# A change to a kernel

A Trainium2 kernel in raw Bass. Each change is traced through the code before it is run; then its result is given, and at the end why.

## The inputs

The reference program's inputs, by name, type and shape:

~~~text
x: float32 [16, 256, 128]
ctx_1024: float32 [16, 64, 128]
fside_BxSxS2_0: float32 [16, 256, 64]
mask_BxS2_ik0: int32 [16, 64]
mask_1x1xSxS2_ik0: int32 [1, 1, 256, 64]
mask_SxS2_bk1: bool [256, 64]
mask_BxS2_bf0: bool [16, 64]
g_xattn: float32 [4]
g_ffn: float32 [4]
L0_xattn_Wq_w: float32 [128, 128]
L0_xattn_Wq_b: float32 [128]
L0_xattn_Wk_w: float32 [128, 128]
L0_xattn_Wk_b: float32 [128]
L0_xattn_Wv_w: float32 [128, 128]
L0_xattn_Wv_b: float32 [128]
L0_xattn_Wo_w: float32 [128, 128]
L0_xattn_Wo_b: float32 [128]
L0_ffn_gate_w: float32 [8, 128]
L0_ffn_W1: float32 [8, 128, 512]
L0_ffn_b1: float32 [8, 512]
L0_ffn_W2: float32 [8, 512, 128]
L0_ffn_b2: float32 [8, 128]
L0_ffn_sW1: float32 [128, 512]
L0_ffn_sb1: float32 [512]
L0_ffn_sW2: float32 [512, 128]
L0_ffn_sb2: float32 [128]
L1_xattn_w_q: float32 [128, 128]
L1_xattn_b_q: float32 [128]
L1_xattn_w_k: float32 [128, 128]
L1_xattn_b_k: float32 [128]
L1_xattn_w_v: float32 [128, 128]
L1_xattn_b_v: float32 [128]
L1_xattn_w_o: float32 [128, 128]
L1_xattn_b_o: float32 [128]
L1_ffn_weight: float32 [128, 128]
L2_xattn_Wq: float32 [128, 128]
L2_xattn_bq: float32 [128]
L2_xattn_Wk: float32 [128, 128]
L2_xattn_bk: float32 [128]
L2_xattn_Wv: float32 [128, 128]
L2_xattn_bv: float32 [128]
L2_xattn_Wo: float32 [128, 128]
L2_xattn_bo: float32 [128]
L2_ffn_w_gate: float32 [128, 16]
L2_ffn_w_noise: float32 [128, 16]
L2_ffn_W1: float32 [16, 128, 256]
L2_ffn_b1: float32 [16, 256]
L2_ffn_W2: float32 [16, 256, 128]
L2_ffn_b2: float32 [16, 128]
L3_xattn_Wq: float32 [128, 128]
L3_xattn_bq: float32 [128]
L3_xattn_Wk: float32 [128, 128]
L3_xattn_bk: float32 [128]
L3_xattn_Wv: float32 [128, 128]
L3_xattn_bv: float32 [128]
L3_xattn_Wo: float32 [128, 128]
L3_xattn_bo: float32 [128]
L3_ffn_switch_w: float32 [128, 8]
L3_ffn_switch_b: float32 [8]
L3_ffn_w1: float32 [8, 128, 512]
L3_ffn_b1: float32 [8, 512]
L3_ffn_w2: float32 [8, 512, 128]
L3_ffn_b2: float32 [8, 128]
~~~

## The kernel

This version passes the check below. Parts that the changes do not touch are left out, as marked.

~~~python
from contextlib import ExitStack
import numpy as np
import concourse.bass as bass
from concourse import mybir
ALU = mybir.AluOpType
ACT = mybir.ActivationFunctionType
AXX = mybir.AxisListType.X
AXXY = mybir.AxisListType.XY
F32 = mybir.dt.float32
I32 = mybir.dt.int32
U32 = mybir.dt.uint32
U8 = mybir.dt.uint8
P = 128
B, S, SK, D = 16, 256, 64, 128
NH, DK = 16, 8
NT = B * S // P
CH = 4
NC = NT // CH
CT = CH * P
QT = S // P
GH = 4
NG = NH // GH
NP = NH // 2
LAYERS = 4
# ... lines 25 to 27 left out
HALF = tuple(c * HT + E0 - 1 for c in CHOICES)
GROUPS = tuple(2 * -(-tiles // CH) for tiles in HALF)
# ... lines 30 to 38 left out
NB = (LAYERS - 1) * B
# ... lines 40 to 44 left out
AHEAD = 2
FIRST, FINAL = -4, NB + 6
# ... lines 47 to 57 left out
        self.scores, self.mx, self.sub, self.t, self.pT, self.o = scores, mx, sub, t, pT, o
# ... lines 59 to 61 left out
        self.dup, self.dact, self.dy, self.copied, self.xgt, self.xgT, self.ye, self.ix = dup, dact, dy, copied, xgt, xgT, ye, ix
# ... lines 63 to 68 left out
def build(nc, ins, out, sorted_x, sorted_y, sorted_z, token_y):
    ctx = ExitStack()
    with ctx:
# ... lines 72 to 80 left out
        ident = sb("ident", [P, P])
        hmask = sb("hmask", [P, GH, SK])
        wat = sb("wat", [P, LAYERS, 4, D])
# ... lines 84 to 87 left out
        bkm = sb("bkm", [P, LAYERS - 1, GH])
# ... lines 89 to 128 left out
        pT = sb("pT", [P, 2, NP, P])
# ... lines 130 to 168 left out
        xq = [kblk[:].rearrange("p s h k -> p (s h k)"), vblk[:].rearrange("p s a c -> p (s a c)")]
# ... lines 170 to 181 left out
        on = vraw[:].rearrange("p s d -> p (s d)")
# ... lines 183 to 189 left out
        lnd0, lnr0, lnb0, lnh0 = (sb(name, [P, NC // 2, CH]) for name in ("lnd0", "lnr0", "lnb0", "lnh0"))
        lnh = sb("lnh", [P, 2, CH])
        bvs = rden[:].rearrange("p s k -> p (s k)")
        psS = pb("psS", (P, NG, 512))
        psT = pb("psT")
        psM = pb("psM")
        psO = pb("psO", (P, 2, 512))
        psV, psB, psY = psO[:, 0, :], psO[:, 1, :], psM[:]
        moe_out = [psO, psS[:, 2:4, :]]
        ld = {n: sem("ld_" + n) for n in "x0 x1 first att0 ctx const attw mask ffn0 ffn1 ffn2 ffn3 gate zero blank".split()}
        def stages(prefix, steps, n):
            sems = {k: sem(f"{prefix}_{k}") for k in steps}
# ... lines 202 to 205 left out
        FF = [Stage(**stages(f"ffn{n}", dict.fromkeys(names.split(), 0), 1)[0])
# ... lines 207 to 215 left out
        s_t, s_pT, s_pv = sem("probs_turned"), sem("probs_turned_kept"), sem("values_weighted")
# ... lines 217 to 219 left out
        s_first, s_part, s_bn1, s_bnq, s_bnf = sem("first_inverse_stds"), sem("half_chunks_combined"), sem("stats_after_experts"), sem("stats_for_queries"), sem("stats_for_ffn")
        s_lnp, s_xn = sem("norm_steps"), sem("normed")
# ... lines 222 to 225 left out
        s_full, s_free = sem("shared_bank_filled"), sem("shared_bank_read")
        s_up, s_relu = sem("four_up"), sem("four_relu")
        s_one = sem("value_ones_preset")
        s_four = sem("four_setup")
# ... lines 230 to 235 left out
        s_sc, s_xl, s_st, s_ga = ([[sem(f"{name}{r}_{s}") for s in range(2)] for r in range(2)]
                                  for name in ("scatter", "sorted_load", "sorted_store", "fetch"))
        s_dev, s_nr, s_nt, s_nk = sem("ffn0_deviations"), sem("ffn0_normed"), sem("ffn0_turned"), sem("ffn0_kept")
# ... lines 239 to 249 left out
        def first_tile(r, g):
            n = GROUPS[r] // 2
            return g // n * HALF[r] + g % n * CH
# ... lines 253 to 255 left out
        def moe_sync(sp_):
# ... lines 257 to 261 left out
            def store(h, g, s, size=CH):
                sp_.wait_ge(*q.ye(h * n + g + 1))
                sp_.dma_start(sorted_y[h][bass.ds(g * CT, size * P), :].rearrange("(t p) d -> p t d", p=P), yb[:, s, 0:size * P].rearrange("p (t d) -> p t d", t=size)).then_inc(s_st[0][s], 16)
# ... lines 265 to 305 left out
        def _(sp_):
            sp_.dma_start(ident[:], ins["ident"]).then_inc(ld["first"], 16)
            for h in range(2):
                sp_.dma_start(x[:, h * HT:(h + 1) * HT, :], ins["x"][h * HT * P:(h + 1) * HT * P].rearrange("(t p) d -> p t d", p=P)).then_inc(ld[f"x{h}"], 16)
            sp_.dma_start(wat[:, 0], ins["wat"][0].rearrange("w i o -> i w o")).then_inc(ld["att0"], 16)
            sp_.dma_start(hmask[:], ins["hmask"]).then_inc(ld["first"], 16)
# ... lines 312 to 320 left out
            for l in range(1, LAYERS):
                sp_.dma_start(wat[:, l], ins["wat"][l].rearrange("w i o -> i w o")).then_inc(ld["attw"], 16)
# ... lines 323 to 354 left out
            if LAST > 7:
                sp_.wait_ge(s_pv, 2 * B * QT)
# ... lines 357 to 361 left out
            for c0, c1 in ((0, NC // 2), (NC // 2, NC // 2 + 2), (NC // 2 + 2, NC - 1), (NC - 1, NC)):
                sp_.wait_ge(*FF[3].x(c1))
# ... lines 364 to 400 left out
        def first_norm_scalar(act, evac_queries):
            q = LN[0]
            def normalise(c):
                t = c * CH + CH - 1
                nc.scalar.activation(xrows[:, t, :], x[:, t, :], ACT.Identity, bias=vr[:, 2, t:t + 1], scale=vr[:, 1, t:t + 1]).then_inc(q.xa.sem, 1)
            def evac(c):
                act.wait_ge(*q.xt(c + 1))
                nc.scalar.activation(xnT[:, c * CT:(c + 1) * CT], psO[:, c % 2, :], ACT.Copy).then_inc(q.xnT.sem, 1)
# ... lines 409 to 421 left out
        def first_norm_tensor(pe, queries, scores):
            q = LN[0]
            def chunk(c):
# ... lines 425 to 428 left out
                for t in range(CH):
                    mm = nc.tensor.transpose(psO[:, c % 2, t * P:(t + 1) * P], xrows[:, c * CH + t, :], ident[:])
# ... lines 431 to 438 left out
            for c in range(2, NC):
                chunk(c)
            pe.wait_ge(*q.xnT(NC))
        def units(unit, tail):
            for k in range(NT + tail):
# ... lines 444 to 453 stand in the diff
            if c > 1:
# ... lines 455 to 465 stand in the diff
                pe.wait_ge(s_nk, c)
            for t in range(CH):
                mm = nc.tensor.transpose(psT[:, t * P:(t + 1) * P], xrows[:, c * CH + t, :], ident[:])
            mm.then_inc(s_nt, 1)
        def keep_chunk(act, c):
            act.wait_ge(s_nt, c + 1)
            nc.scalar.activation(xnT[:, c * CT:(c + 1) * CT], psT[:, :], ACT.Copy).then_inc(s_nk, 1)
# ... lines 473 to 477 left out
        def known(k, low, high=NT + 2):
            return k is None or low <= k < high
        def att_tensor(pe, l):
            q = AT[l]
            def queries(b):
                nc.tensor.matmul(psM[:, 0:S], wat[:, l, 0, :], xnT[:, bass.ds(b * S, S)], start=True, stop=True).then_inc(q.qp.sem, 1)
            def keys_values(b, s):
                nc.tensor.matmul(psM[:, S:S + SK], wat[:, l, 1, :], ctxz[:, bass.ds(b * 2 * SK + SK, SK)], start=True, stop=True)
                for h in range(2):
                    at = S + SK + h * D // 2
# ... lines 488 to 501 stand in the diff
                    r = slice(32 * g, 32 * g + 32)
                    for qt in range(QT):
                        mm = nc.tensor.matmul(psS[:, g, qt * 256:qt * 256 + 256], qTs[r, s, qt * P:(qt + 1) * P],
                                              kblk[r, s, :, :].rearrange("p h k -> p (h k)"), start=True, stop=True)
                mm.then_inc(q.scores.sem, 1)
            def transpose_rows(u, j, h, first):
                if not first:
                    pe.wait_ge(*q.pT(2 * u + h))
                for i in range(4):
                    p = 4 * h + i
                    mm = nc.tensor.transpose(psT[:, i * P:(i + 1) * P], sp[:, j, :].rearrange("p (n a) -> p a n", a=NP)[:, p, :], ident[:])
                mm.then_inc(q.t.sem, 1)
            def times_values(u, s, qt, h):
                pe.wait_ge(*q.pT(2 * u + h + 1))
                for g in (2 * h, 2 * h + 1):
                    for pp in range(2):
                        a = 2 * g + pp
                        mm = nc.tensor.matmul(psO[32 * g:32 * g + 32, qt, 0:P], vblk[:, s, a, :], pT[:, qt, a, :],
                                              start=(pp == 0), stop=(pp == 1), tile_position=(0, 32 * g))
                if h:
                    mm.then_inc(q.o.sem, 1)
            def unit(u, b, s, qt, k):
                j = 2 * s + qt
# ... lines 525 to 533 stand in the diff
                if qt == 0 and known(k, 0, NT - 2 * QT):
                    pe.wait_ge(*q.vraw(b + 2))
                    pe.wait_ge(*q.qT(b + 2))
                    keys_values(b + 2, s)
                    queries(b + 2)
                if known(k, 1, NT + 1):
                    if known(k, 3):
                        pe.wait_ge(*q.x(u - 2))
                    pe.wait_ge(*q.vblk(b + qt))
                    times_values(u - 1, last_s, 1 - qt, 0)
                if known(k, 0, NT):
# ... lines 545 to 556 stand in the diff
                if k >= NT - 2 * QT:
                    router_logits(pe, k - (NT - 2 * QT))
                if qt == 0 and known(k, 0, NT - 2 * QT):
                    scores(b + 2, s, False)
            pe.wait_ge(s_vz, 1)
# ... lines 562 to 572 left out
        def att_scalar(act, l):
            q = AT[l]
            def evac_queries(b, s):
                act.wait_ge(*q.qp(b + 1))
                nc.scalar.activation(qTs[:, s, :], psM[:, 0:S], ACT.Identity, bias=bqk[:, l, 0:1]).then_inc(q.qT.sem, 1)
            def evac_keys_values(b, s, first):
                act.wait_ge(*q.kv(b + 1))
                nc.scalar.activation(kraw[:, s, :], psM[:, S:S + SK], ACT.Identity, bias=bqk[:, l, 1:2]).then_inc(q.kraw.sem, 1)
                if not first:
                    act.wait_ge(*q.vblk(b - 1))
                nc.scalar.activation(vraw[:, s, :], psM[:, S + SK:S + SK + D], ACT.Copy).then_inc(q.vraw.sem, 1)
# ... lines 584 to 586 left out
            def evac_rows(u, qt, h):
                act.wait_ge(*q.t(2 * u + h + 1))
                nc.scalar.activation(pT[:, qt, 4 * h:4 * h + 4, :].rearrange("p a q -> p (a q)"), psT[:, :], ACT.Copy).then_inc(q.pT.sem, 1)
            def output(u, qt):
                act.wait_ge(*q.o(u + 1))
                nc.scalar.activation(attnT[:, qt, :], psO[:, qt, 0:P], ACT.Copy).then_inc(q.attnT.sem, 1)
            def unit(u, b, s, qt, k):
                evac_rows(u, qt, 0)
                if qt == 0 and known(k, 0, NT - 2 * QT):
                    evac_queries(b + 2, s)
                    evac_keys_values(b + 2, s, False)
                evac_rows(u, qt, 1)
                if k:
                    output(u - 1, 1 - qt)
                if turned_at(k) is not None:
# ... lines 602 to 609 stand in the diff
            for b in range(2):
                evac_keys_values(b, b, True)
            first_norm_scalar(act, evac_queries)
            exp_rows(0, 0)
            exp_rows(1, 1)
# ... lines 615 to 618 left out
        def att_vector(dve, l):
            q = AT[l]
            def score_rows(u, b, j, first, early):
                qt = j % 2
                src = psS[:, :, qt * 256:(qt + 1) * 256]
                dve.wait_ge(*q.scores(b + 1))
                nc.vector.tensor_reduce(mx[:, j, :], src.rearrange("p g (h k) -> p k g h", h=GH), AXXY, ALU.max).then_inc(q.mx.sem, 1)
# ... lines 626 to 675 left out
        def att_gpsimd(pool, l):
            q = AT[l]
            def keys(b, s, early):
# ... lines 679 to 681 left out
                nc.gpsimd.tensor_tensor(kblk[:, s, :, :], kraw[:, s, :].rearrange("p (a k) -> p a k", a=1).broadcast_to([P, GH, SK]),
                                        hmask[:, :, :], ALU.mult).then_inc(q.kblk.sem, 1)
# ... lines 684 to 693 left out
            def scale(u, j):
# ... lines 695 to 733 left out
        def route_vector(dve, added):
# ... lines 735 to 772 left out
            many = tmp.rearrange("p t e -> p (t e)").rearrange("p (h e k) -> p h e k", h=2, e=E0)
# ... lines 774 to 820 left out
        def rank_tensor(pe, r):
# ... lines 822 to 824 left out
            nc.tensor.matmul(psT[:, NT * E0:2 * NT * E0], onesm[:, :], cnt, start=True, stop=True).then_inc(s_rank[r], 1)
        CHOSEN, RANKED = 5, 5 + 5 + 2 + 3 + 1 + 3
        SHIFTED = RANKED + 4 + 1
        def route_parts(dve, h):
# ... lines 829 to 841 left out
            def choose():
                dve.wait_ge(s_free, turn["logits", 2 * NC + (h + 1) * (NC // 2) - 1] + 1)
# ... lines 844 to 849 left out
            def rank():
# ... lines 851 to 853 left out
                dve.wait_ge(s_full, turn["rank", h] + 1)
# ... lines 855 to 858 left out
                nc.vector.tensor_tensor(cnt, ps[:, 0], upto[:, src, hh - 1:hh + HT - 1], ALU.add).then_inc(s_free, 1)
                many = tmp.rearrange("p t e -> p (t e)").rearrange("p (e k) -> p e k", e=E0)
# ... lines 861 to 863 left out
            def place_rows():
# ... lines 865 to 868 left out
                dve.wait_ge(s_free, turn["rank", h] + 1)
# ... lines 870 to 892 left out
        def shared_tensor(pe):
# ... lines 894 to 896 left out
            def up(c, blocks=range(nf)):
                pe.wait_ge(s_nk, c + 1)
                for f in blocks:
                    if c:
                        pe.wait_ge(*q.dact((c - 1) * nf + f + 1))
                    nc.tensor.matmul(psS[:, f, :], w1[:, E0, f * P:(f + 1) * P], xnT[:, c * CT:(c + 1) * CT], start=True, stop=True).then_inc(q.dup.sem, 1)
# ... lines 903 to 932 left out
        def shared_scalar(act):
# ... lines 934 to 936 left out
            for c in range(NC):
                s = c % 2
                for f in range(nf):
# ... lines 940 to 942 left out
                    nc.scalar.activation(hT[:, s, f, :], psS[:, f, :], ACT.Gelu, bias=b1[:, 0, E0, f:f + 1]).then_inc(q.dact.sem, 1)
# ... lines 944 to 950 left out
        def moe_tensor(pe, r, norm_of_last=None, logits_of_last=None, ranks_of_second=None):
# ... lines 952 to 966 left out
            def down(j, s, t):
                pe.wait_ge(*q.act(j + 1))
                bank = s
                if r and j >= first_tile(1, SINGLE):
                    bank = j % 2
                    pe.wait_ge(*q.ye(outputs_before(SINGLE) + max(j - 1 - first_tile(1, SINGLE), 0)))
                for f in range(nf):
                    mm = nc.tensor.matmul(moe_out[r][:, bank, t * P:(t + 1) * P], hs[:, j % 2, f, :], wcopy[:, j % 4, 1, f, :], start=(f == 0), stop=(f == nf - 1))
# ... lines 975 to 980 left out
            for g in range(GROUPS[r]):
                pe.wait_ge(*q.xgT(g + 1))
                for t in range(group_size(r, g)):
                    j = first_tile(r, g) + t
                    up(j, g % 2, t)
                    if last:
                        down(*last)
                    last = (j, g % 2, t)
                    if t == 0 and g > 1 and not (r and g >= SINGLE):
# ... lines 990 to 995 stand in the diff
                        logits_of_last(pe)
                    if r and j == RANK_TILE:
                        ranks_of_second(pe)
            down(*last)
        def moe_scalar(act, r, keep_last=None):
            q, nf = FF[3 * r], F0 // P
            func = ACT.Gelu if r == 0 else ACT.Gelu_apprx_tanh
            def evac_group(g):
                act.wait_ge(*q.xgt(g + 1))
                if g > 1:
                    act.wait_ge(*q.up(first_tile(r, g - 1)))
                nc.scalar.activation(xgT[:, g % 2, 0:group_size(r, g) * P], psT[:, 0:group_size(r, g) * P], ACT.Copy).then_inc(q.xgT.sem, 1)
            def gelu(j):
                act.wait_ge(*q.up(j + 1))
                if j > 1:
                    act.wait_ge(*q.y(j - 1))
                for f in range(nf):
                    op = nc.scalar.activation(hs[:, j % 2, f, :], psS[:, j % 2, f * P:(f + 1) * P], func, bias=b1copy[:, j % 4, f:f + 1])
                op.then_inc(q.act.sem, 1)
# ... lines 1015 to 1021 stand in the diff
                        evac_group(g + 1)
        def combine(dve, r, h, cc):
            q, nch = FF[3 * r], CHOICES[r]
            c = h * (NC // 2) + cc
# ... lines 1026 to 1037 left out
        def combine_last(dve, h, cc):
# ... lines 1039 to 1041 left out
            op.then_inc(FF[3].x.sem, 1)
        def moe_vector(dve, r, take_last=None, choose_second=None, rank_second=None, place_second=None, second_gates=None):
            l, nch = 3 * r, CHOICES[r]
            q = FF[l]
            def copy_weights(j):
# ... lines 1047 to 1051 left out
                if t == 0 and g > 1:
                    dve.wait_ge(*q.ye(outputs_before(g - 1) if r else g - 1))
# ... lines 1054 to 1057 left out
            def output_of_one(g, t):
                n = group_size(1, g)
                dve.wait_ge(*q.y(first_tile(1, g) + t + 1))
                if t == 0:
                    dve.wait_ge(*q.copied(first_tile(1, g) + n))
                    dve.wait_ge(s_ys[g % YS], scattered(g % YS, g))
                nc.vector.tensor_tensor(yslots[g % YS][:, t * P:(t + 1) * P], moe_out[1][:, (first_tile(1, g) + t) % 2, t * P:(t + 1) * P], b2copy[:, g % 2, t, :], ALU.add).then_inc(q.ye.sem, 1)
            def outputs(g):
                s, n = g % 2, group_size(r, g)
                dve.wait_ge(*q.y(first_tile(r, g) + n))
                dve.wait_ge(*q.copied(first_tile(r, g) + n))
                if r:
                    if g >= YS:
                        dve.wait_ge(s_ys[g % YS], scattered(g % YS, g))
                    nc.vector.tensor_tensor(yslots[g % YS][:, 0:n * P], moe_out[r][:, s, 0:n * P], b2copy[:, s, 0:n].rearrange("p t d -> p (t d)"), ALU.add).then_inc(q.ye.sem, 1)
                    return
                if g > 1:
                    dve.wait_ge(s_st[r][s], g // 2 * 16)
                nc.vector.tensor_tensor(yb[:, s, 0:n * P], moe_out[r][:, s, 0:n * P], b2copy[:, s, 0:n].rearrange("p t d -> p (t d)"), ALU.add).then_inc(q.ye.sem, 1)
# ... lines 1077 to 1130 left out
        def fetch(pool, r, c, part):
# ... lines 1132 to 1135 left out
            if r == 0 and c >= NC // 2 and part[0] == 0:
                pool.wait_ge(*FF[0].x(NC + c - NC // 2 + 1))
# ... lines 1138 to 1140 left out
        def fetch_half(pool, r, h, chunks):
            for s in range(2):
                pool.wait_ge(s_st[r][s], (h + 1) * GROUPS[r] // 4 * 16)
            for cc in chunks:
                fetch(pool, r, h * (NC // 2) + cc, range(CH * CHOICES[r]))
        def moe_gpsimd(pool, r):
# ... lines 1147 to 1150 left out
            for c in range(NC):
                pool.wait_ge(s_nr, c + 1)
# ... lines 1153 to 1172 left out
        def last_experts_gpsimd(pool):
            q, n = FF[3], GROUPS[1] // 2
            def scatter_outputs(g):
                if g % n == 0:
                    pool.wait_ge(s_ids[g // n], 16)
                for t in range(group_size(1, g)):
                    pool.wait_ge(*q.ye(outputs_before(g) + (t + 1 if g >= SINGLE else 1)))
# ... lines 1180 to 1209 left out
        def setup_vector(dve):
            for l in range(1, LAYERS):
                nc.vector.tensor_scalar(bx[:, l - 1, :], psM[:, l * D:(l + 1) * D], tg[:, l:l + 1], None, ALU.mult).then_inc(s_four, 1)
                nc.vector.tensor_scalar(bkm[:, l - 1, :], hmask[:, :, 0], bqk[:, l, 1:2], None, ALU.mult).then_inc(s_four, 1)
            nc.vector.tensor_copy(ctx3[:, 2::2], ctx3[:, 1::2]).then_inc(s_four, 1)
# ... lines 1215 to 1218 left out
            nc.vector.tensor_scalar(gc2[:, :], tg[:, LAYERS + 2:LAYERS + 3].broadcast_to([P, E2]), low * top, None, ALU.mult).then_inc(s_four, 1)
            dve.wait_ge(s_four, at + 1)
            nc.vector.tensor_scalar(gc2[:, 1:2], tg[:, LAYERS + 2:LAYERS + 3], top, None, ALU.mult).then_inc(s_four, 1)
            dve.wait_ge(s_four, at + 2)
            nc.vector.tensor_scalar(b2c[:], b22[:, 0, :], gc2[:, 0:1], None, ALU.mult).then_inc(s_four, 1)
            for e in range(E2):
                nc.vector.tensor_scalar(w22[:, e], w22[:, e], gc2[:, e:e + 1], None, ALU.mult).then_inc(s_four, 1)
            for e in range(1, E2):
                dve.wait_ge(s_four, at + 2 + E2 + e)
                nc.vector.scalar_tensor_tensor(b2c[:], b22[:, e, :], gc2[:, e:e + 1], b2c[:], ALU.mult, ALU.add).then_inc(s_four, 1)
        FOUR_SET = 2 * (LAYERS - 1) + 1 + 2 + 1 + E2 + E2 - 1
        def layer(n):
            return 1 + n // B
        def query_norm(n):
            return (n + 4) // 2 if n % 2 == 0 and 0 <= (n + 4) // 2 < NB // 2 else None
        def ffn_norm(n):
            return (n - 4) // 2 if n % 2 == 0 and 0 <= (n - 4) // 2 < 3 * B // 2 else None
        def keys_at(n):
            return {-3: (1, 0), 0: (1, 1), 2: (2, 0), 4: (2, 1), 14: (3, 0), 16: (3, 1)}.get(n)
        def values_at(n):
            return {-1: (1, 0), 1: (1, 1), 3: (1, 2), 5: (1, 3), 6: (2, 0), 8: (2, 1), 10: (2, 2), 12: (2, 3),
                    17: (3, 0), 18: (3, 1), 20: (3, 2), 22: (3, 3)}.get(n)
# ... lines 1241 to 1249 stand in the diff
        def up_at(n):
            return up_step.index(n) if n in up_step else None
        def down_at(n):
            return up_at(n - 1)
        CLOSING, OWN_SHIFT = 2 * NC + NC // 2 - 1, NU - 2
        def quick(c):
            return c is not None and c > 2 * NC + 1
        def behind(c):
            return quick(c) and c != CLOSING
        def logits_at(n):
# ... lines 1260 to 1265 left out
            return c if c < 3 * NC and behind(c) else None
        def normalise_ffn(n):
            return ffn_norm(n) if quick(ffn_norm(n)) else None if quick(ffn_norm(n - 1)) else ffn_norm(n - 1)
        def turn_ffn(n):
            return ffn_norm(n - 1) if quick(ffn_norm(n - 1)) else None if quick(ffn_norm(n - 2)) else ffn_norm(n - 2)
        def scatter_at(n):
# ... lines 1272 to 1287 stand in the diff
            if quick(logits_at(n)):
                turn["logits", logits_at(n)] = len(turn)
            if behind(turn_ffn(n)):
                normed["ffn", turn_ffn(n)] = len(normed)
                turn["ffn", turn_ffn(n)] = len(turn)
            if ternary_at(n) is not None:
                turn["ternary", ternary_at(n)] = len(turn)
            if down_at(n) is not None:
                turn["down", down_at(n)] = len(turn)
            if combine_at(n) is not None:
                turn["fetched", combine_at(n)] = len(turn)
            if n == RANK_AT:
                turn["rank", 0] = len(turn)
        turn["rank", 1] = len(turn)
        def precomputed(kind, c):
            return kind == "query" and c < NC // 2
        inverse = {}
        for n in range(FIRST, FINAL):
            count = len(set(inverse.values()))
            for kind, c in (("query", query_norm(n)), ("ffn", ffn_norm(n))):
                if c is not None and not precomputed(kind, c):
                    inverse[kind, c] = count
        def inverted(n):
            chunks = sorted(c % NC for c in (query_norm(n), ffn_norm(n)) if c is not None)
            return slice(chunks[0], chunks[-1] + 1, max(chunks[-1] - chunks[0], 1)), len(chunks)
        place = {}
        for n in range(FIRST, FINAL):
            both = [(kind, c) for kind, c in (("query", query_norm(n)), ("ffn", ffn_norm(n))) if c is not None]
            for use in both:
                place[use] = sorted(c % NC for _, c in both).index(use[1] % NC)
# ... lines 1318 to 1320 left out
        def keysof(l):
            return keysZ[l].rearrange("p (b j k) -> p b j k", b=B, j=GH)
        def normed_rows(use):
            kind, c = use
            if kind == "ffn" and c >= 2 * NC:
                k = c - 2 * NC
# ... lines 1327 to 1332 stand in the diff
                    pe.wait_ge(s_free, turn[use])
            def keys(l, h):
                take_bank(("keys", l, h))
                nc.tensor.matmul(psB, wat[:, l, 1, :], ctx3[:, 1 + h * B:1 + (h + 1) * B:2, :], start=True, stop=True).then_inc(s_full, 1)
            def values(l, g):
                take_bank(("values", l, g))
                for b in range(4 * g, 4 * g + 4):
                    mm = nc.tensor.matmul(psB[:, b % 4 * D:b % 4 * D + D], ctxz[:, 2 * SK * b + SK:2 * SK * b + 3 * SK], wat[:, l, 2, :], start=True, stop=True)
                mm.then_inc(s_full, 1)
            def norm_rows(use):
                pe.wait_ge(s_xn, normed[use] + 1)
                take_bank(use)
                for t in range(CH):
                    mm = nc.tensor.transpose(psB[:, t * P:(t + 1) * P], normed_rows(use)[:, t, :], ident[:])
                mm.then_inc(s_full, 1)
            def logits(c):
                pe.wait_ge(s_free, turn["ffn", c] + 1)
# ... lines 1350 to 1352 left out
                mm.then_inc(s_full, 1)
            def ranks(h):
# ... lines 1355 to 1358 left out
                nc.tensor.matmul(psB[:, HT * E0:2 * HT * E0], onesm[:, :], oh, start=True, stop=True).then_inc(s_full, 1)
            def queries(n):
                pe.wait_ge(s_free, turn["query", n // 2] + 1)
                if n > AHEAD + 2:
                    pe.wait_ge(s_res, n - AHEAD - 2)
                nc.tensor.matmul(psY[:, 0:S], wat[:, layer(n), 0, :], xq[n // 2 % 2][:, n % 2 * S:n % 2 * S + S], start=True, stop=True).then_inc(s_qp, 1)
            def scores(n):
                pe.wait_ge(s_qT, n + 1)
                pe.wait_ge(s_free, turn["keys", layer(n), n % B // 8] + 1)
                if n:
                    pe.wait_ge(s_add, 2 * n)
                if up_at(n - AHEAD) is not None:
                    pe.wait_ge(s_relu, 4 * (up_at(n - AHEAD) + 1))
# ... lines 1372 to 1387 left out
            def weigh_values(u):
                n, qt = divmod(u, QT)
                pe.wait_ge(s_pT, 2 * u + 2)
                pe.wait_ge(s_free, turn["values", layer(n), n % B // 4] + 1)
# ... lines 1392 to 1407 left out
            def turn_heads(n):
                pe.wait_ge(s_on, n + 1)
                if n + 2 + AHEAD < NB:
                    pe.wait_ge(s_qT, n + AHEAD + 3)
# ... lines 1412 to 1421 left out
            def ternary(c):
                pe.wait_ge(s_free, turn["ffn", c] + 1)
# ... lines 1424 to 1426 left out
                mm.then_inc(s_full, 1)
            def four_up(i, n):
                c = B // 2 + i // 2
                pe.wait_ge(s_free, turn["ffn", c] + 1)
                pe.wait_ge(s_add, min(2 * (n + AHEAD), NU))
                if i:
                    pe.wait_ge(s_relu, 4 * i)
                for k in range(4):
                    e, f = 2 * (i % 2) + k // 2, k % 2
                    nc.tensor.matmul(psS[:, k, :], w21[:, e, f * P:(f + 1) * P], xf[c % 2], start=True, stop=True).then_inc(s_up, 1)
            def four_down(i):
                pe.wait_ge(s_relu, 4 * i + 4)
                take_bank(("down", i))
                for t in range(CH):
                    for k in range(4):
# ... lines 1442 to 1449 stand in the diff
                    turn_probs(2 * n, 0)
                if 0 <= n + AHEAD < NB:
                    queries(n + AHEAD)
                if 0 <= 2 * n - 1 < NU:
                    weigh_values(2 * n - 1)
                if 0 <= n < NB:
                    turn_probs(2 * n, 1)
                if 0 <= n - 2 < NB:
# ... lines 1458 to 1464 stand in the diff
                if up_at(n) is not None:
# ... lines 1466 to 1472 stand in the diff
                if quick(logits_at(n)):
                    logits(logits_at(n))
                if behind(turn_ffn(n)):
                    norm_rows(("ffn", turn_ffn(n)))
                if ternary_at(n) is not None:
                    ternary(ternary_at(n))
                if down_at(n) is not None:
# ... lines 1480 to 1488 left out
                if 0 <= n + AHEAD < NB:
# ... lines 1490 to 1497 left out
        def stream_scalar(act):
            def keep_keys(l, h):
                act.wait_ge(s_full, turn["keys", l, h] + 1)
                for j in range(GH):
                    op = nc.scalar.activation(keysof(l)[:, h * 8:h * 8 + 8, j, :], psB.rearrange("p (b k) -> p b k", b=8), ACT.Identity,
                                              bias=bkm[:, l - 1, j:j + 1], scale=hmask[:, j, 0:1])
                op.then_inc(s_free, 1)
            def keep_values(l, g):
                act.wait_ge(s_full, turn["values", l, g] + 1)
                at = valsZ[l][:, 0:VW].rearrange("p (b a c) -> p b a c", b=B, c=NV)[:, g * 4:(g + 1) * 4]
                for e in range(2):
                    op = nc.scalar.activation(at[:, :, :, e * DK:(e + 1) * DK], psB.rearrange("p (b e a d) -> p e b a d", b=4, e=2, d=DK)[:, e],
                                              ACT.Copy, scale=sel[:, e:e + 1])
                op.then_inc(s_free, 1)
            def keep_probs(u, h):
# ... lines 1513 to 1518 stand in the diff
                if n > 1:
                    act.wait_ge(s_s, n - 1)
                nc.scalar.activation(qTs[:, n % 2, :], psY[:, 0:S], ACT.Identity, bias=bqk[:, layer(n), 0:1]).then_inc(s_qT, 1)
            def keep_outputs(n):
                act.wait_ge(s_pv, 2 * n + 2)
                if n:
                    act.wait_ge(s_oN, n)
                nc.scalar.activation(oTs[:], psV, ACT.Copy).then_inc(s_oT, 1)
            def keep_heads(n):
# ... lines 1528 to 1530 left out
                nc.scalar.activation(onT, psY[:, S:2 * S], ACT.Copy).then_inc(s_onT, 1)
            def keep_normed(use):
                act.wait_ge(s_full, turn[use] + 1)
                nc.scalar.activation((xq if use[0] == "query" else xf)[use[1] % 2], psB, ACT.Copy).then_inc(s_free, 1)
            def normalise(use):
                c, m, k = use[1] % NC, normed[use], place[use]
                if m > 1:
                    act.wait_ge(s_full, turn[[v for v in normed if normed[v] == m - 2][0]] + 1)
                to = normed_rows(use)
                if precomputed(*use):
                    act.wait_ge(s_first, 1)
                    scale, bias = lnr0[:, c], lnb0[:, c]
                else:
                    act.wait_ge(s_rstd, inverse[use] + 1)
                    scale, bias = lnr[:, k], lnb[:, k]
                for t in range(CH):
                    op = nc.scalar.activation(to[:, t, :], x[:, c * CH + t, :], ACT.Identity, bias=bias[:, t:t + 1], scale=scale[:, t:t + 1])
                op.then_inc(s_xn, 1)
            def scale_fetched(k):
                use, cc, first = turn["fetched", k], k // 2, NT // 2 + 2 * k
                act.wait_ge(s_free, use)
                act.wait_ge(s_ga[0][cc % 2], (NC // 4 + cc // 2 + 1) * CHOICES[0] * CH * 16)
                for i in range(CHOICES[0]):
                    for t in (first, first + 1):
                        at = i * S + (t - first) * P
                        op = nc.scalar.activation(psB[:, at:at + P], fetched[:, (t - NT // 2) * CHOICES[0] + i, :], ACT.Copy, scale=pw[:, i, t:t + 1])
                op.then_inc(s_full, 1)
            def four_relu(i, k):
                act.wait_ge(s_up, 4 * i + k + 1)
                if k == 0 and i > 1:
                    act.wait_ge(s_full, turn["down", i - 2] + 1)
                e, f = 2 * (i % 2) + k // 2, k % 2
                nc.scalar.activation(fourT[:, i % 2, k, :], psS[:, k, :], ACT.Relu, bias=b21[:, e, f:f + 1]).then_inc(s_relu, 1)
            act.wait_ge(s_four, FOUR_SET)
            for n in range(FIRST, NB + 3):
                if 0 <= n < NB:
                    keep_probs(2 * n, 0)
                if 0 <= n + AHEAD < NB:
                    keep_queries(n + AHEAD)
                if 0 <= n - 1 < NB:
                    keep_outputs(n - 1)
                if 0 <= n < NB:
# ... lines 1573 to 1579 stand in the diff
                if 0 <= n < NB:
                    keep_probs(2 * n + 1, 0)
                if behind(turn_ffn(n)):
                    keep_normed(("ffn", turn_ffn(n)))
# ... lines 1584 to 1590 stand in the diff
                if normalise_ffn(n) is not None and not quick(normalise_ffn(n)):
                    normalise(("ffn", normalise_ffn(n)))
                if combine_at(n) is not None:
# ... lines 1594 to 1600 stand in the diff
                if n == NB + 2:
                    gates_scalar(act, 0)
            def keep_last(act):
                keep_normed(("ffn", 3 * NC - 1))
            return keep_last
        def stream_vector(dve):
            def add_bias(u):
                n, qt = divmod(u, QT)
                l, b = layer(n), n % B
# ... lines 1610 to 1612 left out
                bias = bias2[:, qt, :] if l == 2 else (bias1 if l == 1 else bias3)[:, b, qt, :]
                nc.vector.tensor_tensor(ring[:, u % NS, :].rearrange("p (g h k) -> p g h k", g=NG, h=GH),
                                        psS[:, :, qt * 256:(qt + 1) * 256].rearrange("p g (h k) -> p g h k", h=GH),
                                        bias.rearrange("p k -> p () () k").broadcast_to([P, NG, GH, SK]), ALU.add).then_inc(s_add, 1)
# ... lines 1617 to 1635 left out
            def add_attention(n):
# ... lines 1637 to 1640 left out
                nc.vector.scalar_tensor_tensor(xt, psY[:, 0:S], tg[:, l:l + 1], xt, ALU.mult, ALU.add).then_inc(s_res, 1)
# ... lines 1642 to 1644 left out
            def take_logits(c):
                use, t = turn["logits", c], c % (NC // 2) * CH
                dve.wait_ge(s_full, use + 1)
                nc.vector.tensor_tensor(rt3[(c - 2 * NC) // (NC // 2)][:, 0, t:t + CH, :], psB[:, 0:CH * E0].rearrange("p (t e) -> p t e", e=E0),
                                        swb[:, :].rearrange("p e -> p () e").broadcast_to([P, CH, E0]), ALU.add).then_inc(s_free, 1)
            def combine_part(k):
                use, first = turn["fetched", k], NT // 2 + 2 * k
                xt = x[:, first:first + 2, :].rearrange("p a d -> p (a d)")
                dve.wait_ge(s_full, use + 1)
                nc.vector.tensor_tensor(xt, psB[:, 0:S], xt, ALU.add).then_inc(s_part, 1)
                dve.wait_ge(s_part, k + 1)
                nc.vector.tensor_tensor(xt, psB[:, S:2 * S], xt, ALU.add).then_inc(s_free, 1)
                dve.wait_ge(s_free, use + 1)
# ... lines 1658 to 1662 left out
            def add_ternary(c):
                use = turn["ternary", c]
                dve.wait_ge(s_full, use + 1)
                xt = x[:, CH * c:CH * c + CH, :].rearrange("p a d -> p (a d)")
                nc.vector.scalar_tensor_tensor(xt, psB, tg[:, LAYERS + 1:LAYERS + 2], xt, ALU.mult, ALU.add).then_inc(s_free, 1)
                dve.wait_ge(s_free, use + 1)
                query_stats(c)
            def add_four(i):
                use, c = turn["down", i], i // 2
                dve.wait_ge(s_full, use + 1)
                dve.wait_ge(s_b2, c + 1)
                xt = x[:, CH * c:CH * c + CH, :].rearrange("p a d -> p (a d)")
                nc.vector.tensor_tensor(xt, psB, xt, ALU.add).then_inc(s_free, 1)
                if i % 2:
                    dve.wait_ge(s_free, use + 1)
                    query_stats(c)
            dve.wait_ge(*FF[0].ye(GROUPS[0]))
            for keep in (valsA, valsB):
                nc.vector.memset(keep[:, VW:VW + 32 - NV], 0.0)
                nc.vector.tensor_copy(keep[:, 0:VW].rearrange("p (a c) -> p a c", c=NV)[:, :, 2 * DK:NV],
                                      sel[:, :].rearrange("p e -> p () e").broadcast_to([P, B * NP, 2])).then_inc(s_one, 1)
# ... lines 1684 to 1725 left out
        def stream_gpsimd(pool):
# ... lines 1727 to 1730 left out
            def spread(n, use):
                if normed[use]:
                    pool.wait_ge(s_xn, normed[use])
# ... lines 1734 to 1736 left out
            def add_row(use, row, done):
                c = use[1]
                pool.wait_ge(s_xn, normed[use] + 1)
                xt = x[:, c % NC * CH:c % NC * CH + CH, :]
                nc.gpsimd.tensor_tensor(xt, xt, row.rearrange("p d -> p () d").broadcast_to([P, CH, D]), ALU.add).then_inc(done, 1)
            pool.wait_ge(s_four, FOUR_SET)
            pool.wait_ge(s_bn1, CH * (NC // 2))
            deviations(pool, st[:].rearrange("p (c t) s -> p c t s", c=NC)[:, 0:NC // 2], lna0[:], lnd0[:], lnr0[:], lnb0[:], lnh0[:], s_first)
            for n in range(FIRST, FINAL):
                cq, cf = query_norm(n), ffn_norm(n)
                lastq, lastf = query_norm(n - 1), ffn_norm(n - 2)
                if cq is not None:
                    pool.wait_ge(*((s_bn1, CH * (cq + 1)) if cq < NC else (s_bnq, CH * (cq - NC + 1))))
                if cf is not None:
                    pool.wait_ge(s_bnf, CH * (cf + 1))
                if cq is not None and cq >= NC // 2 or cf is not None:
                    spread(n, ("query", cq) if cq is not None else ("ffn", cf))
                if 0 <= 2 * (n + AHEAD) - 2 < OWN_SHIFT:
                    shift(2 * (n + AHEAD) - 2)
                if lastf is not None and NC <= lastf < 2 * NC:
                    add_row(("ffn", lastf), b2c[:], s_b2)
                if lastq is not None:
# ... lines 1759 to 1766 stand in the diff
                    scatter_rows(pool, 0, scatter_at(n))
        @block.tensor
        def _(pe):
            pe.wait_ge(ld["first"], 2 * 16)
            pe.wait_ge(s_setup, 1)
# ... lines 1772 to 1778 left out
        def _(act):
# ... lines 1780 to 1789 left out
        def _(dve):
# ... lines 1791 to 1806 left out
            dve.wait_ge(ld["first"], 2 * 16)
# ... lines 1808 to 1820 left out
        def _(pool):
            pool.wait_ge(ld["ctx"], 16)
            pool.wait_ge(ld["first"], 2 * 16)
# ... lines 1824 to 1892 left out
~~~

## The check

Each version is built for the chip and then run in the instruction-level simulator with its race detector on. The run must end, and the outputs must be finite and agree with the reference within bounds. A version can fail by a data race, a semaphore race, a deadlock, NaN or inf, wrong values, a read of memory that it has not written, or a refusal by the build. The simulator fills memory that was never written with NaN and refuses most reads of bytes that still belong to an earlier tile.

## Change 1, to the kernel above

~~~diff
--- before.py
+++ after.py
@@ -444,10 +444,11 @@
                 unit(k, k // QT, k // QT % 2, k % QT, k)
         def spread_at(k):
             return (k - 6) // 4 if k % 4 == 2 and k > 5 else None
-        def normed_at(k):
-            return (k - 7) // 4 if k % 4 == 3 and k > 6 else None
+        NORM_AT = {4 * c + 9 + 2 * i: (c, range(2 * i, 2 * i + 2)) for c in range(NC - 3) for i in range(2)}
+        NORM_AT.update({NT - 3: (NC - 3, range(0, 2)), NT - 2: (NC - 3, range(2, CH)), NT - 1: (NC - 2, range(CH))})
+        TURN_AT = {4 * c + 12: c for c in range(NC - 3)} | {NT - 1: NC - 3, NT: NC - 2}
         def turned_at(k):
-            return (k - 8) // 4 if k % 4 == 0 and k > 7 else None
+            return TURN_AT.get(k)
         def spread_chunk(pool, c):
             s = c % 2
             pool.wait_ge(s_stat, NT + CH * (c + 1))
@@ -455,11 +456,12 @@
                 pool.wait_ge(s_nr, c - 1)
             rows_ = st[:].rearrange("p (c t) s -> p c t s", c=NC)[:, c:c + 1]
             deviations(pool, rows_, lna[:, s:s + 1], lnd[:, s:s + 1], lnr[:, s:s + 1], lnb[:, s:s + 1], lnh[:, s:s + 1], s_dev)
-        def normalise_chunk(act, c):
+        def normalise_chunk(act, c, tiles=range(CH)):
             act.wait_ge(s_dev, c + 1)
-            for t in range(CH):
+            for t in tiles:
                 op = nc.scalar.activation(xrows[:, c * CH + t, :], x[:, c * CH + t, :], ACT.Identity, bias=lnb[:, c % 2, t:t + 1], scale=lnr[:, c % 2, t:t + 1])
-            op.then_inc(s_nr, 1)
+            if t == CH - 1:
+                op.then_inc(s_nr, 1)
         def turn_chunk(pe, c):
             pe.wait_ge(s_nr, c + 1)
             if c:
@@ -488,14 +490,9 @@
                     mm = nc.tensor.matmul(psM[:, at:at + D // 2], ctxz[:, b * 2 * SK + (1 - h) * SK:b * 2 * SK + (3 - h) * SK],
                                           wat[:, l, 2, h * D // 2:(h + 1) * D // 2], start=True, stop=True)
                 mm.then_inc(q.kv.sem, 1)
-            def keep_clock(bank, count):
-                for _ in range(count):
-                    nc.tensor.matmul(bank, ident[:], ident[:], start=True, stop=True)
             def scores(b, s, first):
                 if not first:
                     pe.wait_ge(*q.sub(2 * b))
-                if not isinstance(b, int) or b > 1:
-                    keep_clock(psS[:, 0, 0:P], 4)
                 pe.wait_ge(*q.qT(b + 1))
                 pe.wait_ge(*q.kblk(b + 1))
                 for g in range(NG):
@@ -525,9 +522,6 @@
                 last_s = s if qt else 1 - s
                 if turned_at(k - 1) is not None:
                     pe.wait_ge(s_nk, turned_at(k - 1) + 1)
-                if known(k, 1, NT):
-                    pe.wait_ge(*q.pT(2 * u))
-                    keep_clock(psT[:, 0:P], 3)
                 if known(k, 0, NT):
                     pe.wait_ge(*q.prob(u + 1))
                     transpose_rows(u, j, 0, k == 0)
@@ -545,12 +539,12 @@
                     transpose_rows(u, j, 1, False)
                 if known(k, 1, NT + 1):
                     times_values(u - 1, last_s, 1 - qt, 1)
+                if turned_at(k) is not None:
+                    pe.wait_ge(*q.pT(min(2 * u + 2, 2 * NT)))
+                    turn_chunk(pe, turned_at(k))
                 if known(k, 2):
                     pe.wait_ge(*q.attnT(u - 1))
                     nc.tensor.matmul(psO[:, qt, 256:256 + D], attnT[:, qt, :], wat[:, l, 3, :], start=True, stop=True).then_inc(q.y.sem, 1)
-                if turned_at(k) is not None:
-                    pe.wait_ge(*q.pT(min(2 * u + 2, 2 * NT)))
-                    turn_chunk(pe, turned_at(k))
                 if k == NT - 2 * QT:
                     pe.wait_ge(*q.vraw(B))
                     pe.wait_ge(*q.qT(B))
@@ -602,8 +596,8 @@
                     keep_chunk(act, turned_at(k))
                 if known(k, 0, NT - 3):
                     exp_rows(u + 3, (2 * s + qt + 3) % 4)
-                if normed_at(k) is not None:
-                    normalise_chunk(act, normed_at(k))
+                if k in NORM_AT:
+                    normalise_chunk(act, *NORM_AT[k])
             act.wait_ge(ld["att0"], 6 * 16)
             act.wait_ge(s_rn, 5)
             nc.scalar.activation(vr[:, 2], vr[:, 0], ACT.Sqrt).then_inc(LN[0].std.sem, 1)
@@ -990,6 +984,10 @@
                         pe.wait_ge(*q.ye(g - 1))
                     if t == 1 and g + 1 < GROUPS[r]:
                         transpose_group(g + 1)
+                    if r == 0 and j == KEYS_TILE:
+                        early_keys_tensor(pe)
+                    if r == 0 and j == ROWS_TILE:
+                        early_rows_tensor(pe)
                     if r and j == 0:
                         norm_of_last(pe)
                     if r and j == 1:
@@ -1015,7 +1013,14 @@
             evac_group(0)
             for g in range(GROUPS[r]):
                 for t in range(group_size(r, g)):
-                    gelu(first_tile(r, g) + t)
+                    j = first_tile(r, g) + t
+                    gelu(j)
+                    if r == 0 and KEYS_TILE < j <= KEYS_TILE + GH:
+                        early_keys_scalar(act, j - KEYS_TILE - 1)
+                    if r == 0 and FIRST_TILE <= j < FIRST_TILE + CH // 2:
+                        early_norm_scalar(act, range(2 * (j - FIRST_TILE), 2 * (j - FIRST_TILE) + 2))
+                    if r == 0 and j == ROWS_TILE + 1:
+                        early_rows_scalar(act)
                     if r and g == t == 0:
                         keep_last(act)
                     if t == 1 and g + 1 < GROUPS[r]:
@@ -1241,9 +1246,9 @@
         def combine_at(n):
             return n - 2 if 0 <= n - 2 < NC else None
         def fetch_at(n):
-            many = {-1: 3, 0: 3, 1: 3, 2: 3, 3: 3, 4: 3, 5: 2, 6: 2, 7: 2}
+            many = {-1: 5, 0: 4, 1: 3, 2: 4, 3: 3, 4: 3, 5: 3, 6: 3, 7: 4}
             first = sum(many[k] for k in many if k < n)
-            return [(NC // 2 + 1 + k // 8, k % 8) for k in range(first, first + many.get(n, 0))]
+            return [(NC // 2 + k // 8, k % 8) for k in range(first, first + many.get(n, 0))]
         def ternary_at(n):
             return (n - 7) // 2 if n % 2 and 0 <= (n - 7) // 2 < B // 2 else None
         up_step = [23 + i for i in range(2 * NC)]
@@ -1272,16 +1277,17 @@
             return {NB - 2: range(0, 12), NB: range(12, 16)}.get(n)
         RANK_AT = NB - 4
         RANK_TILE, PLACE_TILE = 4, 7
-        turn = {}
-        normed = {}
+        KEYS_TILE, FIRST_TILE, ROWS_TILE = 64, 73, 76
+        turn = {("keys", 1, 0): 0, ("query", 0): 1}
+        normed = {("query", 0): 0}
         for n in range(FIRST, FINAL):
             if logits_at(n) is not None and not quick(logits_at(n)):
                 turn["logits", logits_at(n)] = len(turn)
             for kind, c in (("query", query_norm(n - 1)), ("ffn", turn_ffn(n))):
-                if c is not None and not (kind == "ffn" and behind(c)):
+                if c is not None and not (kind == "ffn" and behind(c)) and (kind, c) != ("query", 0):
                     normed[kind, c] = len(normed)
                     turn[kind, c] = len(turn)
-            if keys_at(n):
+            if keys_at(n) and keys_at(n) != (1, 0):
                 turn[("keys",) + keys_at(n)] = len(turn)
             if values_at(n):
                 turn[("values",) + values_at(n)] = len(turn)
@@ -1327,6 +1333,31 @@
                 return rows_low[:, k * CH:(k + 1) * CH, 0:D] if k < LOW else rows_high[:, (k - LOW) * CH:(k - LOW + 1) * CH, 0:D]
             return xn[:, normed[use] % 2]
         ctx3 = ctxz[:].rearrange("p (b k) -> p b k", k=SK)
+        def early_keys_tensor(pe):
+            pe.wait_ge(s_four, FOUR_SET)
+            nc.tensor.matmul(psY, wat[:, 1, 1, :], ctx3[:, 1:1 + B:2, :], start=True, stop=True).then_inc(s_full, 1)
+        def early_keys_scalar(act, j):
+            if j == 0:
+                act.wait_ge(s_full, turn["keys", 1, 0] + 1)
+            op = nc.scalar.activation(keysof(1)[:, 0:8, j, :], psY.rearrange("p (b k) -> p b k", b=8), ACT.Identity, bias=bkm[:, 0, j:j + 1], scale=hmask[:, j, 0:1])
+            if j == GH - 1:
+                op.then_inc(s_free, 1)
+        def early_norm_scalar(act, tiles):
+            if tiles[0] == 0:
+                act.wait_ge(s_first, 1)
+            for t in tiles:
+                op = nc.scalar.activation(normed_rows(("query", 0))[:, t, :], x[:, t, :], ACT.Identity, bias=lnb0[:, 0, t:t + 1], scale=lnr0[:, 0, t:t + 1])
+            if tiles[-1] == CH - 1:
+                op.then_inc(s_xn, 1)
+        def early_rows_tensor(pe):
+            pe.wait_ge(s_xn, 1)
+            pe.wait_ge(s_free, turn["query", 0])
+            for t in range(CH):
+                mm = nc.tensor.transpose(psY[:, t * P:(t + 1) * P], normed_rows(("query", 0))[:, t, :], ident[:])
+            mm.then_inc(s_full, 1)
+        def early_rows_scalar(act):
+            act.wait_ge(s_full, turn["query", 0] + 1)
+            nc.scalar.activation(xq[0], psY, ACT.Copy).then_inc(s_free, 1)
         def stream_tensor(pe):
             def take_bank(use):
                 if turn[use]:
@@ -1442,8 +1473,9 @@
                         e, f = 2 * (i % 2) + k // 2, k % 2
                         mm = nc.tensor.matmul(psB[:, t * P:(t + 1) * P], fourT[:, i % 2, k, t * P:(t + 1) * P], w22[:, e, f, :], start=(k == 0), stop=(k == 3))
                 mm.then_inc(s_full, 1)
-            pe.wait_ge(*FF[0].ye(GROUPS[0]))
             for n in range(FIRST, NB + 3):
+                if n == 1 - AHEAD:
+                    pe.wait_ge(*FF[0].ye(GROUPS[0]))
                 if logits_at(n) is not None and not quick(logits_at(n)):
                     logits(logits_at(n))
                 if 0 <= n < NB:
@@ -1458,7 +1490,7 @@
                     turn_heads(n - 2)
                 if 0 <= n - 1 < NB:
                     turn_outputs(n - 1)
-                if query_norm(n - 1) is not None:
+                if query_norm(n - 1):
                     norm_rows(("query", query_norm(n - 1)))
                 if turn_ffn(n) is not None and not behind(turn_ffn(n)):
                     norm_rows(("ffn", turn_ffn(n)))
@@ -1466,7 +1498,7 @@
                     four_up(up_at(n), n)
                 if 0 <= n < NB:
                     turn_probs(2 * n + 1, 0)
-                if keys_at(n):
+                if keys_at(n) and keys_at(n) != (1, 0):
                     keys(*keys_at(n))
                 if values_at(n):
                     values(*values_at(n))
@@ -1513,6 +1545,9 @@
                 act.wait_ge(s_t, 2 * u + h + 1)
                 if h == 0 and u > 1:
                     act.wait_ge(s_pv, u - 1)
+                if h == 0 and u == 1:
+                    for s in range(2):
+                        act.wait_ge(s_st[0][s], GROUPS[0] // 2 * 16)
                 nc.scalar.activation(pT[:, u % 2, 4 * h:4 * h + 4, :].rearrange("p a q -> p (a q)"), psT[:, :], ACT.Exp).then_inc(s_pT, 1)
             def keep_queries(n):
                 act.wait_ge(s_qp, n + 1)
@@ -1573,7 +1608,7 @@
                     keep_probs(2 * n, 1)
                 if 0 <= n - 2 < NB:
                     keep_heads(n - 2)
-                if query_norm(n - 1) is not None:
+                if query_norm(n - 1):
                     keep_normed(("query", query_norm(n - 1)))
                 if turn_ffn(n) is not None and not behind(turn_ffn(n)):
                     keep_normed(("ffn", turn_ffn(n)))
@@ -1584,7 +1619,7 @@
                 if up_at(n) is not None:
                     for k in range(4):
                         four_relu(up_at(n), k)
-                if keys_at(n):
+                if keys_at(n) and keys_at(n) != (1, 0):
                     keep_keys(*keys_at(n))
                 if values_at(n):
                     keep_values(*values_at(n))
@@ -1594,7 +1629,7 @@
                     scale_fetched(combine_at(n))
                 if 0 <= n < NB:
                     keep_probs(2 * n + 1, 1)
-                if query_norm(n) is not None:
+                if query_norm(n):
                     normalise(("query", query_norm(n)))
                 if quick(normalise_ffn(n)):
                     normalise(("ffn", normalise_ffn(n)))
@@ -1759,8 +1794,9 @@
                     add_row(("query", lastq), bx[:, layer(2 * lastq) - 1, :], s_bx)
                 if 0 <= 2 * (n + AHEAD) - 1 < OWN_SHIFT:
                     shift(2 * (n + AHEAD) - 1)
-                if n == FIRST:
-                    fetch_half(pool, 0, 1, range(1))
+                if n == 1 - AHEAD:
+                    for s in range(2):
+                        pool.wait_ge(s_st[0][s], GROUPS[0] // 2 * 16)
                 for c, m in fetch_at(n):
                     fetch(pool, 0, c, range(m, m + 1))
                 if scatter_at(n) is not None:
~~~

### Trace

1. Hunks in order, with NT=32, CH=4, NC=8.
   - `NORM_AT`/`TURN_AT` replace `normed_at`, and `turned_at` is rewritten (xrows, lnb/lnr, s_nr, psT, xnT).
   - `normalise_chunk` takes tiles.
   - `keep_clock` goes (psS, psT), with one pT wait.
   - `turn_chunk` moves ahead of the y matmul.
   - The act unit uses `NORM_AT`.
   - moe_tensor and moe_scalar gain early keys, norm and rows (psM, keysZ, xn, kblk, s_full, s_free, s_xn).
   - `fetch_at` covers chunk 4.
   - `turn`/`normed` are preseeded.
   - The early helpers are added.
   - The PE's ye wait moves to n=-1.
   - Guards skip query 0 and keys (1,0).
   - `keep_probs` gains s_st waits.
   - The pool's FIRST fetch becomes s_st waits at n=-1.

2. Norm schedule. Chunks 0..4 normalise at k=9/11, 13/15, 17/19, 21/23, 25/27. Chunk 5 does so at 29/30 and chunk 6 at 31. They turn at 12, 16, 20, 24, 28, 31, 32. Spread runs at 4c+6: 6, 10, ..., 26, 30. Every norm follows its spread and every turn follows its norm: chunk 5 ends at act unit 30 and turns at 31, and chunk 6 ends at 31 and turns at 32. All seven chunks are covered, as in the old maps.

3. Is the lnb/lnr slot reused too early? Spread c waits `s_nr, c - 1`, so chunk c-2 must be finished. For c=2 at k=14, chunk 0 ends at k=11. `if t == CH - 1` increments s_nr only on the last piece, once per chunk. At c=6 (k=30) s_nr must reach 5, and chunk 4 ended at 27. No overwrite of live slots.

4. Can the moved `turn_chunk` lock? At k=31 the PE waits pT(64), which act gives in `evac_rows(31, 1)` before `keep_chunk`. It also waits s_nk 5 (k=28) and s_nr 6 (k=30). None of these needs the y matmul of k=31. At k=32, chunk 6 needs tiles 24..27, and tile 27's y is issued at k=29. The next unit waits `turned_at(k - 1) + 1` before touching psT. At k=32, `min(2 * u + 2, 2 * NT)` keeps the target at 64. The cycle does not form.

5. Removed `pe.wait_ge(*q.pT(2 * u))`: for k>0 `transpose_rows(..., first=False)` with h=0 waits q.pT(2u) itself. The scores filler wrote psS under start=True, and scores overwrites its region; the wait on `q.sub(2 * b)` stays. Nothing depended on filler values.

6. Tile numbers. HALF[0]=CHOICES[0]*16+E0-1. The 24 old fetches over three chunks give 8 per chunk, so CHOICES[0]=2. If E0=8, HALF=39, GROUPS[0]=20 and tiles are 0..77. The E0 line is left out; `psT[:, NT * E0:2 * NT * E0]` allows at most 8. Keys go at PE tile 64, act pieces at 65..68, norm at 73/74, rows at PE 76, act at 77: all exist. With E0=8 each piece runs once.

7. Handshake. Early keys increments s_full to 1; act's j=0 waits turn 0+1=1; after j=3 s_free is 1. Rows wait s_xn 1 and s_free 1, and s_full goes to 2; act waits 2, then s_free is 2. `queries(0)` waits turn["query",0]+1=2. Later uses start at len(turn)=2: query 1 at n=-1 waits s_free 2. The falsy test `if query_norm(n)` skips exactly chunk 0 and None. Keys (1,0) is excluded from turn, PE and act alike. Counts agree.

8. Does psM hold anything live at tile 64? moe round 0 writes psS, psO and psT. `setup_vector` reads psM for bx, and `pe.wait_ge(s_four, FOUR_SET)` orders keys after all its steps, including the ctx3 copy and bkm. psY is one 512-column bank, and both new PE writes fit. Act reads it behind s_full. Bank sharing is closed.

9. Deadlock question: is `setup_vector` issued before the vector's tile-64 work? The calling lines (1791 to 1820) are left out. Likewise s_first needs s_bn1 16, from first-half combines whose place in moe_vector is left out. Act waits for it at tile 73. A call after moe would lock, but no printed line shows that.

10. x chunk 0: act reads it after s_first, which follows the stats of the combined rows. The pool's `add_row` waits s_xn normed+1=1, incremented on the last early tile. On act, norm 1 uses xn slot 1, and m=2 waits s_full of query 0, value 2. Ordered.

11. keysZ, xn and kblk are now written during moe. The aliases of keysZ and xn are in omitted lines. kblk belongs to finished layer-0 attention, and the printed moe lines do not use it. No overlap is visible.

12. PE ye wait at n=-1. Before it, n=-2 issues `queries(0)` into psM and `scores(0)` into psS. The last `down` waited q.act for the final tile, so all gelus have left psS. The first psB writer, query 1's rows or values (1,0), is at n=-1, after the wait. psO stays protected.

13. Fetches: 5,4,3,4,3,3,3,3,4 sum to 32, chunks 4..7. Cumulative totals: n=0 is 9, n=2 is 16, n=5 is 25, n=7 is 32. `scale_fetched` needs chunk 4 at n=2, chunk 5 at n=4, chunk 6 at n=6 and chunk 7 at n=8. Each is issued earlier. The s_st threshold 20//2*16=160 equals the old (1+1)*20//4*16, and it sits before the first fetch, so DRAM reads follow all stores. m=0 still triggers the slot wait in `fetch`.

14. Pool shifts 0 and 1 now precede the s_st wait. Can act then write pT over a pending yb store? The added waits at `h == 0 and u == 1` demand 160 on both s_st before pT[:, 1]. The pT[:, 0] write of u=0 has none. yb's 1024 elements per partition would fit pT[:, 1] exactly, though its placement is left out. The store's completion count is the full one, as the DMA page of the Trainium skill requires for landed data. Half 1 is closed.

15. Operands: the early activations read PSUM or SBUF with fp32 output, and the transposes go to PSUM. All are legal, with no new allocation. The wat[:, 1] load is waited in unseen lines; psM's per-layer products in setup suggest attention weights are already waited.

16. Weighing: no printed fault. The riskiest new access is the early use of psM and keysZ during the experts; the psM part is closed by `pe.wait_ge(s_four, FOUR_SET)` and the s_free waits. The remaining risk is a hang or alias race in unseen lines. The forecast is a pass.

Verdict before the run: it passes the check (chance of passing: 74 in 100).

### Result

The version passed the check. It also gave the right result on a Trainium2 chip.

## Why change 1 passed

A near version failed with a data race:

~~~text
RaceCondition: Single-core race (core 0)
WRITE(pT) without proper synchronization with prior op READ(pT) that updates sorted_store0_0 to 160, but this WRITE only waited on sorted_store0_0 >= 144. The prior op is SDMA packets on HWDGE queue of SP (qSPDynamicHW) engines 0,1,2,3,4,5,6,7,8,9,10,11,12,13,14,15 (#118 on engine 0).
Prior Instruction I-241 :  SP DMACopy wait:S[ffn0_ye]>=19 out=[dt.float32@sorted_y1_set+524288:[[128, 128], [16384, 4], [1, 128]]] in=[dt.float32@pT_set+1024:[[2048, 128], [128, 4], [1, 128]]] queue=qSPDynamicHW mode=Copy oob_is_err=True cce_op=AluOpType.bypass single_packet=False ant_dge_precooked=True  update:S[sorted_store0_0]+=16
[cut]
~~~

From that version to this one:

~~~diff
--- before.py
+++ after.py
@@ -1546,4 +1546,7 @@
                 if h == 0 and u > 1:
                     act.wait_ge(s_pv, u - 1)
+                if h == 0 and u == 1:
+                    for s in range(2):
+                        act.wait_ge(s_st[0][s], GROUPS[0] // 2 * 16)
                 nc.scalar.activation(pT[:, u % 2, 4 * h:4 * h + 4, :].rearrange("p a q -> p (a q)"), psT[:, :], ACT.Exp).then_inc(s_pT, 1)
             def keep_queries(n):
~~~

The easiest place to break is `pT[:, 1]`. The message's source, `pT_set+1024` with row 2048, is that half: the store copies `yb` slot 0 from there. Its wait `ffn0_ye>=19` equals `h * n + g + 1` with h=1, n=10, g=8, the tenth and last store on `sorted_store0_0`, reaching 160.

Before the change, `fetch_half(pool, 0, 1, range(1))` at `n == FIRST` waited for 2*20//4*16 = 160 on both store semaphores, ahead of every pool shift. The change moves that wait to `n == 1 - AHEAD`, after `shift(0)` and `shift(1)`, so rows 0 and 1 likely no longer inherit it. Row 0 writes `pT[:, 0]`, outside the store's bytes. Row 1 writes `pT[:, 1]`. Row 2 onward has the pool's wait ahead of its shift.

In `keep_probs`, `act.wait_ge(s_st[0][s], GROUPS[0] // 2 * 16)` under `h == 0 and u == 1` demands 160 on both before that write. Without these three lines the run reports a WRITE of pT that waited only for 144, the value `outputs(18)` demands by `g // 2 * 16`. The cut message does not name the writer; it is likely `keep_probs(1, 0)`.

The rule comes from the message and the DMA page: only the full increment shows that a transfer is finished. The near version on a chip: not run.

The trace in hindsight. Step 14 decided it: shifts 0 and 1 precede the pool's wait, and the 160 demanded at u == 1 closes `pT[:, 1]`. Recounts agree: HALF 39, 20 groups, 32 fetches, store threshold 160.

Step 14 left the placement of `yb` open; the near run's offset 1024 settles it for slot 0, and the pass without a wait at u=0 shows that u=0 needs none. Step 16 named psM and keysZ as riskiest, although the near run shows pT was the exposed one. Step 6 assumed E0=8; the message's 19 fits n=10. Steps 9, 11 and 15 rested on left-out lines (place of `setup_vector`, aliases, the weight load); the pass settles those for the checker, and the chip run gave the right result.

To carry over. When a change moves a DMA-completion wait later on one engine, list the work now ahead of it and check that each later writer of the DMA's source buffer, aliases included, still waits for the last transfer's full count.
